# A change to a kernel

A Trainium2 kernel in Tile for eight cores. Each change is traced through the code before it is run; then its result is given, and at the end why.

## The inputs

From the reference program:

~~~python
kernel_name = 'mk_prb_d2_jaxref_r4_4eaf77'
~~~

The reference program's inputs, by name, type and shape, before any split over the cores:

~~~text
L0_attn_x: bfloat16 [8, 512, 256]
L0_attn_W_qkv: bfloat16 [256, 768]
L0_attn_b_qkv: bfloat16 [768]
L0_ffn_centroids: bfloat16 [8, 256]
L0_ffn_ln_g: bfloat16 [8, 256]
L0_ffn_ln_b: bfloat16 [8, 256]
L0_ffn_w1: bfloat16 [8, 1024, 256]
L0_ffn_b1: bfloat16 [8, 1024]
L0_ffn_w2: bfloat16 [8, 256, 1024]
L0_ffn_b2: bfloat16 [8, 256]
L1_attn_Wqkv_w: bfloat16 [768, 256]
L1_attn_Wqkv_b: bfloat16 [768]
L1_attn_conv_w: bfloat16 [256, 256, 3]
L1_attn_conv_b: bfloat16 [256]
L1_attn_out_w: bfloat16 [256, 256]
L1_attn_out_b: bfloat16 [256]
L1_ffn_U1: bfloat16 [256, 64]
L1_ffn_V1: bfloat16 [64, 1024]
L1_ffn_b1: bfloat16 [1024]
L1_ffn_U2: bfloat16 [1024, 64]
L1_ffn_V2: bfloat16 [64, 256]
L1_ffn_b2: bfloat16 [256]
~~~

## The kernel

This version passes the check below. Parts that the changes do not touch are left out, as marked.

~~~python
import struct
from concourse import mybir
import concourse.bass as bass
F32 = mybir.dt.float32
BF = mybir.dt.bfloat16
I32 = mybir.dt.int32
U32 = mybir.dt.uint32
F16 = mybir.dt.float16
AF = mybir.ActivationFunctionType
ALU = mybir.AluOpType
AX = mybir.AxisListType
NEG = -1e30
SHIFT0 = 30.0
CAP = 112
# ... lines 15 to 22 stand in the diff
def fill(eng, ap, bits):
    return eng.memset(ap.bitcast(F32), struct.unpack("<f", struct.pack("<HH", bits, bits))[0])
B_ONE, B_M30 = 0x3F80, 0xC1F0
def bcast(ap, n):
    return ap.unsqueeze(2).to_broadcast([ap.shape[0], ap.shape[1], n])
class Plan:
    def __init__(self, pools):
        self.free = dict(P=0.0, V=0.0, A=0.0, G=0.0)
        self.slots = {k: [0.0] * n for k, n in pools.items()}
        self.count = {k: 0 for k in pools}
        self.done = {}
        self.items = []
    def add(self, name, fn, deps=(), after=(), pe=0.0, post=(), pool=None, prio=0, lat=0.0):
        self.items.append((name, fn, tuple(deps), tuple(after), pe, tuple(post), pool, prio, lat))
    def start(self, it):
        name, fn, deps, after, pe, post, pool, prio, lat = it
        t = 0.0
# ... lines 40 to 47 stand in the diff
        while self.items:
            best = []
            for i, it in enumerate(self.items):
                if all(d in self.done for d in it[2]) and all(d in self.done for d in it[3]):
                    best.append((self.start(it), -it[7], i))
            lo = min(b[0] for b in best)
            t, _, i = min((b for b in best if b[0] <= lo + 0.2), key=lambda b: (b[1], b[2]))
            name, fn, deps, after, pe, post, pool, prio, lat = self.items.pop(i)
            fn()
            if pe:
                t += pe + 0.03
                self.free["P"] = t
            for e, d in post:
# ... lines 61 to 68 stand in the diff
    PE, V, A, G = nc.tensor, nc.vector, nc.scalar, nc.gpsimd
    out = outs[0]
    lp = nc.allow_low_precision("bf16 tiles")
    lp.__enter__()
    order = tc.manual_schedule(engines={mybir.EngineType.PE, mybir.EngineType.DVE, mybir.EngineType.Activation, mybir.EngineType.Pool})
    order.__enter__()
    def nosync(later, earlier):
        tc.add_manual_dep(
            later.ins, earlier.ins.name,
            mybir.DependencyInfo(mybir.DependencyClass.NoSync, mybir.DependencyReason.DATA),
            reason="order")
# ... lines 80 to 88 stand in the diff
        nc.sync.dma_start(out=x[:, 0:2, :], in_=xin[:, 0:2, :])
        nc.scalar.dma_start(out=x[:, 2:4, :], in_=xin[:, 2:4, :])
        cen = cp.tile([8, 256], BF, name="cen")
        nc.sync.dma_start(out=cen[:], in_=ins["L0_ffn_centroids"][:, :])
        w0 = cp.tile([128, 2, 768], BF, name="w0")
        nc.scalar.dma_start(out=w0[:], in_=ins["L0_attn_W_qkv"].rearrange("(k p) n -> p k n", p=128))
# ... lines 95 to 101 stand in the diff
                in_=src.rearrange("(g h d) -> g h d", g=n, h=4))
# ... lines 103 to 113 stand in the diff
        nc.sync.dma_start(out=rows[R_LB:R_LB + 2, :], in_=ins["L0_ffn_ln_b"][bass.ds(pid, 1), :].rearrange("e (k p) -> (e k) p", p=128))
        nc.sync.dma_start(out=rows[R_B1:R_B1 + 8, :], in_=ins["L0_ffn_b1"][bass.ds(pid, 1), :].rearrange("e (k p) -> (e k) p", p=128))
        def row_bc(name, src):
            t = cp.tile([128, 256], BF, name=name)
# ... lines 118 to 120 left out
        w1n = cp.tile([128, 8, 256], BF, name="w1n")
        nc.sync.dma_start(out=w1n[:], in_=ins["L0_ffn_w1"][bass.ds(pid, 1), :, :].rearrange("e (t p) d -> p (e t) d", p=128))
        w2n = cp.tile([128, 2, 1024], BF, name="w2n")
        nc.sync.dma_start(out=w2n[:], in_=ins["L0_ffn_w2"][bass.ds(pid, 1), :, :].rearrange("e (t p) f -> p (e t) f", p=128))
        b2e = row_bc("b2e", ins["L0_ffn_b2"][bass.ds(pid, 1), :].rearrange("e d -> (e d)"))
# ... lines 126 to 132 left out
        v1 = cp.tile([64, 1024], BF, name="v1")
# ... lines 134 to 149 left out
        ident = cp.tile([128, 128], BF, name="ident")
        G.affine_select(out=ident[:], in_=ones[:], pattern=[[1, 128]], compare_op=ALU.is_equal, fill=0.0, base=0, channel_multiplier=-1)
# ... lines 152 to 158 left out
        G.affine_select(out=earlier[:], in_=ones[:], pattern=[[1, 128]], compare_op=ALU.is_gt, fill=0.0, base=0, channel_multiplier=-1)
        slots = cp.tile([128, 8 * CAP], F16, name="slots")
        G.iota(slots[:], pattern=[[1, 8 * CAP]], base=0, channel_multiplier=0, allow_small_or_imprecise_dtypes=True)
        xT = wk.tile([128, 2, 512], BF, name="xT")
        vec = cp.tile([128, NR], F32, name="vec")
# ... lines 164 to 167 left out
        for hb in range(2):
            tp = ps_m.tile([128, 2, 256], BF, tag="m", name="tpr")
            for i in range(2):
                for k in range(2):
# ... lines 172 to 178 stand in the diff
            for t in (2 * hb, 2 * hb + 1):
                V.bn_stats(out=st[:, t, :], in_=x[:, t, :])
# ... lines 181 to 183 left out
        V.tensor_scalar(out=ve[:], in0=mv[:, :, 1], scalar1=EPS, scalar2=None, op0=ALU.add)
        ve2 = wk.tile([128, 4], F32, name="ve2")
        V.tensor_scalar(out=ve2[:], in0=mv[:, :, 1], scalar1=1.0 + EPS, scalar2=EPS * EPS, op0=ALU.mult, op1=ALU.add)
        rstd = wk.tile([128, 4], F32, name="rstd")
        G.tensor_tensor(out=rstd[:], in0=ve[:], in1=mhalf[:], op=ALU.pow)
        s2 = wk.tile([128, 4], F32, name="s2")
# ... lines 190 to 196 stand in the diff
            for k in range(2):
                PE.matmul(pr[:, t, :], lhsT=xT[:, k, t * 128:(t + 1) * 128], rhs=cT[:, k, :], start=(k == 0), stop=(k == 1))
        csum = wk.tile([128, 8], F32, name="csum")
        V.tensor_copy(csum[:], pcs[:])
        aff = wk.tile([128, 4, 8], F32, name="aff")
        muc = wk.tile([128, 4, 8], F32, name="muc")
        V.tensor_tensor(out=muc[:], in0=bcast(mv[:, :, 0], 8), in1=csum[:].unsqueeze(1).to_broadcast([128, 4, 8]), op=ALU.mult)
        V.tensor_tensor(out=aff[:], in0=pr[:], in1=muc[:], op=ALU.subtract)
        mx = wk.tile([128, 4], F32, name="mx")
        V.tensor_reduce(out=mx[:], in_=aff[:], axis=AX.X, op=ALU.max)
        eq = wk.tile([128, 4, 8], F32, name="eq")
        V.tensor_tensor(out=eq[:], in0=aff[:], in1=bcast(mx[:], 8), op=ALU.is_equal)
        xn = wk.tile([128, 4, 256], BF, name="xn")
        nmr = wk.tile([128, 4], F32, name="nmr")
        V.scalar_tensor_tensor(out=nmr[:], in0=mv[:, :, 0], scalar=-1.0, in1=rstd[:], op0=ALU.mult, op1=ALU.mult)
        for t in range(2):
            A.activation(out=xn[:, t, :], in_=x[:, t, :], func=AF.Identity, bias=nmr[:, t:t + 1], scale=rstd[:, t:t + 1])
        V.tensor_tensor(out=eq[:], in0=eq[:], in1=desc[:], op=ALU.mult)
        cm = wk.tile([128, 4], F32, name="cm")
        V.tensor_reduce(out=cm[:], in_=eq[:], axis=AX.X, op=ALU.max)
        oh = wk.tile([128, 4, 8], BF, name="oh")
        V.tensor_tensor(out=oh[:], in0=desc[:], in1=bcast(cm[:], 8), op=ALU.is_equal)
# ... lines 219 to 221 left out
        tp = ps_m.tile([128, 2, 512], BF, tag="m", name="tpx")
# ... lines 223 to 235 left out
        V.tensor_scalar(out=hn[:, 0, :], in0=x[:, 0, :], scalar1=mv[:, 0, 0:1], scalar2=s2[:, 0:1], op0=ALU.subtract, op1=ALU.mult)
        pos = wk.tile([128, 4, 8], F32, name="pos")
        V.tensor_tensor(out=pos[:], in0=pc[:], in1=oh[:], op=ALU.mult)
        ixs = wk.tile([128, 4], F32, name="ixs")
        V.tensor_reduce(out=ixs[:], in_=pos[:], axis=AX.X, op=ALU.add)
        S = wk.tile([128, 4, 8, CAP], BF, tag="b1", name="S")
# ... lines 242 to 249 left out
        kT = wk.tile([128, 4, 512], BF, name="kT0")
        def proj0(g, ek=V, eq_=A):
# ... lines 252 to 263 left out
        def projv(t):
            p = ps_m.tile([128, 256], F32, tag="m", name="pv")
            for k in range(2):
                PE.matmul(p[:], lhsT=xnT[:, k, t * 128:(t + 1) * 128], rhs=w0[:, k, 512:768], start=(k == 0), stop=(k == 1))
            V.tensor_tensor(out=v32[:, t, :, 0:16], in0=p[:].rearrange("p (h d) -> p h d", d=16), in1=bv0[:].rearrange("p (h d) -> p h d", d=16), op=ALU.add)
# ... lines 269 to 281 left out
        with tc.collective(replica_groups=ALL8, shared_outs=[recv[:]], sems=1) as cc:
            inc = cc.remote_dma_broadcast_einops(
                recv.rearrange("p r k c -> p r (k c)"), disp.rearrange("p s k c -> p s (k c)"),
                remote_sem=cc.sems[0], rearrange="R P S F -> S P R F")
            cc.wait_inc(cc.sems[0], inc, acquire=[recv[:]])
        zl = wk.tile([128, 4], F32, name="zl")
        V.tensor_tensor(out=zl[:], in0=mx[:], in1=rstd[:], op=ALU.mult)
        alpha = wk.tile([128, 4], F32, name="alpha")
        A.activation(out=alpha[:], in_=zl[:], func=AF.Tanh, bias=0.0, scale=0.5)
        V.tensor_scalar(out=alpha[:], in0=alpha[:], scalar1=0.5, scalar2=0.5, op0=ALU.mult, op1=ALU.add)
        ixm = wk.tile([128, 4], F32, name="ixm")
        V.tensor_scalar(out=ixm[:], in0=ixs[:], scalar1=float(8 * CAP - 1), scalar2=None, op0=ALU.min)
# ... lines 294 to 296 left out
        w1T = wk.tile([128, 2, 1024], BF, name="w1T")
# ... lines 298 to 332 stand in the diff
        G.memset(hot[:, 0, 4:32], 1.0)
        spread = cp.tile([128, 2, 4, 2, 16], BF, name="spread")
        idq = ident.rearrange("p (c s) -> p c s", s=32)
# ... lines 336 to 338 left out
        ctx1 = wk.tile([128, 2, 514], BF, name="ctx1")
        G.memset(ctx1[:, :, 0:1], 0.0)
        G.memset(ctx1[:, :, 513:514], 0.0)
        obs = cp.tile([128, 256], F32, name="obs")
        G.tensor_tensor(out=obs[:], in0=ob[:], in1=fb2[:], op=ALU.add)
# ... lines 344 to 346 left out
        rh = wk.tile([128, 2, 8, CAP], BF, name="rh")
        hT = wk.tile([128, 8, 8, CAP], BF, tag="b2", name="hT")
# ... lines 349 to 364 stand in the diff
                o0[g] = ps_o.tile([128, 512], F32, tag="o", name="o0")
            for hh in range(4):
                PE.matmul(o0[g][32 * hh:32 * hh + 32, :], lhsT=v32[:, kt, 4 * g + hh, :], rhs=Ps0[g, kt, hh % 2][:, hh // 2, :],
                          start=(kt == 0), stop=(kt == 3), skip_group_check=True)
        def norm0(g):
            T = pp.tile([128, 16, 32], F32, tag="T0", bufs=2, name="T0")
            V.transpose(out=T[:], in_=o0[g][:].rearrange("p (j m) -> p m j", m=16))
            V.reciprocal(out=rd0[:, g, :], in_=T[:, :, 16])
            V.tensor_tensor(out=at[:, g, :].rearrange("p (m d) -> p m d", d=16), in0=T[:, :, 0:16], in1=bcast(rd0[:, g, :], 16), op=ALU.mult)
            G.tensor_tensor(out=rx[:, g, :], in0=rx[:, g, :], in1=at[:, g, :], op=ALU.add)
        def proj0_one(g, isq):
            p = ps_m.tile([128, 512], F32, tag="m", name="pqk")
            dst, off, bias = (qT, 0, R_Q0) if isq else (kT, 512, R_K0)
            for k in range(2):
# ... lines 379 to 395 stand in the diff
                         after=[("v0", g, kt - 1)] if kt else ([("v0", g - 1, 3)] if g else []), pe=640 * COL, prio=4)
            plan.add(("n0", g), lambda g=g: norm0(g), deps=[("v0", g, 3)], post=[("V", 1.3), ("G", 0.5)], prio=5)
        def ew1(k):
            tp = ps_m.tile([128, 8, 128], BF, tag="m", name="tw1")
            for f in range(8):
                PE.transpose(tp[:, f, :], w1n[:, f, k * 128:(k + 1) * 128], ident[:])
            V.tensor_copy(w1T[:, k, :], tp[:].rearrange("p f c -> p (f c)"))
        def ew2(h):
            tp = ps_m.tile([128, 4, 2, 128], BF, tag="m", name="tw2")
            for f in range(4):
                for k in range(2):
                    PE.transpose(tp[:, f, k, :], w2n[:, k, (4 * h + f) * 128:(4 * h + f + 1) * 128], ident[:])
            V.tensor_copy(w2T[:, 4 * h:4 * h + 4, :], tp[:].rearrange("p f k c -> p f (k c)"))
# ... lines 409 to 411 left out
        def ffn1(ch, f):
            p = ps_m.tile([128, 4, CAP], F32, tag="m", name="pf1")
            for k in range(2):
                PE.matmul(p[:], lhsT=w1T[:, k, f * 128:(f + 1) * 128], rhs=rh[:, k, ch * 4:ch * 4 + 4, :], start=(k == 0), stop=(k == 1))
            V.tensor_scalar(out=hT[:, f, ch * 4:ch * 4 + 4, :], in0=p[:], scalar1=vec[:, R_B1 + f:R_B1 + f + 1], scalar2=0.0, op0=ALU.add, op1=ALU.max)
        def ffn2(r):
            p = ps_m.tile([CAP, 256], F32, tag="m", name="pf2")
            for f in range(8):
                PE.matmul(p[:], lhsT=hT[:, f, r, :], rhs=w2T[:, f, :], start=(f == 0), stop=(f == 7))
            V.tensor_tensor(out=ysend[:, r, :], in0=p[:], in1=b2e[0:CAP, :], op=ALU.add)
        def send_back():
            yret3 = yret[:, :].rearrange("(r p) d -> p r d", p=CAP)
            with tc.collective(replica_groups=ALL8, shared_outs=[yret3], sems=1) as cc:
                inc = cc.remote_dma_broadcast_einops(
                    yret3, ysend[:], remote_sem=cc.sems[0], rearrange="R P S F -> S P R F")
                cc.wait_inc(cc.sems[0], inc, acquire=[yret3])
# ... lines 428 to 461 stand in the diff
                for i in range(2):
# ... lines 463 to 472 stand in the diff
        rs1 = wk.tile([128, 4], F32, name="rs1")
        xn1 = wk.tile([128, 4, 256], BF, name="xn1")
        xn1T = wk.tile([128, 2, 512], BF, name="xn1T")
        def l1_stats(t):
            V.scalar_tensor_tensor(out=x1[:, t, :], in0=yg[t][:], scalar=alpha[:, t:t + 1], in1=rx[:, t, :], op0=ALU.mult, op1=ALU.add)
            V.bn_stats(out=st1[:, t, :], in_=x1[:, t, :])
            V.bn_aggr(out=mv1[:, t, :], in_=st1[:, t, :])
        def l1_rstd(hb):
            a, b = 2 * hb, 2 * hb + 2
            V.tensor_scalar(out=ve1[:, a:b], in0=mv1[:, a:b, 1], scalar1=EPS, scalar2=None, op0=ALU.add)
            G.tensor_tensor(out=rs1[:, a:b], in0=ve1[:, a:b], in1=mhalf[:, a:b], op=ALU.pow)
        def l1_norm(t):
            V.tensor_scalar(out=xn1[:, t, :], in0=x1[:, t, :], scalar1=mv1[:, t, 0:1], scalar2=rs1[:, t:t + 1], op0=ALU.subtract, op1=ALU.mult)
        def l1_bias(t):
            G.tensor_tensor(out=x1[:, t, :], in0=x1[:, t, :], in1=obs[:], op=ALU.add)
        def l1_trans(hb):
            tp = ps_m.tile([128, 2, 256], BF, tag="m", name="tp1")
            for i in range(2):
# ... lines 491 to 516 stand in the diff
                                in1=bv1[:].rearrange("p (c b d) -> p c b d", b=2, d=16)[:, :, b, :], op=ALU.add)
        for t in range(4):
            plan.add(("x1", t), lambda t=t: l1_stats(t), deps=[("yg", t), ("n0", t)], post=[("V", 1.0)], prio=9)
        for hb in range(2):
            ts = (2 * hb, 2 * hb + 1)
            plan.add(("rs", hb), lambda hb=hb: l1_rstd(hb), deps=[("x1", t) for t in ts], post=[("V", 0.1), ("G", 0.6)], prio=9)
# ... lines 523 to 578 stand in the diff
                    acc[qb] = (ps_o.tile([128, 2, 256], F32, tag="o", name="num"), ps_o.tile([128, 256], F32, tag="o", name="den"))
                num, den = acc[qb]
                P = Ps[qb, g, pi, blk]
                for kt, c0, q0, n in segments(qb, blk):
                    fin = kt == (1 if qb == 0 else 3)
                    for dn in range(2):
                        for i, hh in enumerate(PAIRS[pi]):
                            h = 4 * g + hh
                            c, o, b = (h % 8) // 2, h // 8, h % 2
                            if dn == 0:
                                PE.matmul(num[32 * c:32 * c + 32, o, q0:q0 + n], lhsT=v4[:, kt, h // 2, b, :], rhs=P[:, i, c0:c0 + n],
# ... lines 590 to 595 left out
            def Fa(qb):
                num, den = acc[qb]
                denS = pp.tile([128, 256], F32, tag="denS", bufs=1, name="denS")
                A.copy(denS[:], den[:])
                numS = pp.tile([128, 2, 256], F32, tag="numS", bufs=2, name="numS")
                A.copy(numS[:], num[:])
                fin_[qb] = denS, numS
            def Fb(qb):
                rdn = pp.tile([128, 256], BF, tag="rdn", bufs=2, name="rdn")
                V.reciprocal(out=rdn[:], in_=fin_[qb][0][:])
                fin_[qb] += (rdn,)
            def Fc(qb):
                denS, numS, rdn = fin_[qb]
                lo = col0 + 256 * qb
                rb = ps_m.tile([128, 2, 256], F32, tag="m", name="rb")
                for o in range(2):
                    PE.matmul(rb[:, o, :], lhsT=spread[:, o].rearrange("p c b d -> p (c b d)"), rhs=rdn[:], start=True, stop=True)
# ... lines 613 to 630 stand in the diff
                    for pi in range(2):
# ... lines 632 to 661 stand in the diff
        def lr1():
            p = ps_m.tile([64, 512], F32, tag="m", name="pp1")
            for k in range(2):
                PE.matmul(p[:], lhsT=u1[:, k, :], rhs=xn1T[:, k, :], start=(k == 0), stop=(k == 1))
            V.tensor_copy(p1[:], p[:])
        def lr2(f):
            p = ps_m.tile([128, 512], F32, tag="m", name="ph1")
            PE.matmul(p[:], lhsT=v1[:, f * 128:(f + 1) * 128], rhs=p1[:], start=True, stop=True)
            A.activation(out=gl[:, f, :], in_=p[:], func=AF.Gelu_apprx_tanh, bias=vec[:, R_F1 + f:R_F1 + f + 1], scale=1.0)
        def lr3():
            p = ps_m.tile([64, 512], F32, tag="m", name="pq2")
# ... lines 673 to 682 stand in the diff
        attention(1, q2T, 1, ctx2, 0, lambda qb, j: [("conv", j)], [("lr2", 7)])
        xo = [wk.tile([128, 2, 256], BF, name=f"xo{qb}") for qb in range(2)]
        def outp(t):
            p = ps_m.tile([128, 256], F32, tag="m", name="po")
            for k in range(2):
                PE.matmul(p[:], lhsT=ctx2[:, k, t * 128:(t + 1) * 128], rhs=owt[:, k, :], start=(k == 0), stop=False)
            PE.matmul(p[:], lhsT=q2r[:, t * 128:(t + 1) * 128], rhs=v2[:], start=False, stop=True)
            V.tensor_tensor(out=xo[t // 2][:, t % 2, :], in0=p[:], in1=x1[:, t, :], op=ALU.add)
        def finish(qb):
            ev = every[qb]
            with tc.collective(replica_groups=ALL8, shared_outs=[ev[:]], sems=1) as cc:
                inc = cc.remote_dma_broadcast_einops(ev[:], xo[qb].rearrange("p a d -> p (a d)"), remote_sem=cc.sems[0], repeat="R p f -> S p R f")
                cc.wait_inc(cc.sems[0], inc, acquire=[ev[:]])
            ev4 = ev.rearrange("p r (t d) -> p r t d", d=256)
# ... lines 697 to 703 stand in the diff
    order.__exit__(None, None, None)
    lp.__exit__(None, None, None)
~~~

## The check

Each version is built for the chip and then run in the instruction-level simulator with its race detector on. The run must end, and the outputs must be finite and agree with the reference within bounds. A version can fail by a data race, a semaphore race, a deadlock, NaN or inf, wrong values, a read of memory that it has not written, or a refusal by the build. The simulator fills memory that was never written with NaN and refuses most reads of bytes that still belong to an earlier tile. Tile gives a tile its slot at its first write; tiles of one tag take their slots in the order in which the code first writes them, while other ready work may be reordered; a deadlock over slots is found when the kernel is built. The race detector takes semaphore waits and drains, with what follows from them, as order. Queue order serves between TensorE's matmuls and transposes, except in the row-tile case below; on another engine it does not order a compute instruction's write after an earlier compute instruction's read, whatever the distance. It also counts as data races, when nothing orders them, two engines on one PSUM bank and 32-partition quadrant, reads included; two matmuls from different row tiles of one tiling mode into one bank and quadrant; and two Pool instructions in which different Q7 cores both read or both write the same 16 partitions, the cores being counted from each operand's start partition. A wait on an engine's compute instruction covers its earlier compute instructions. Most reads of SBUF or PSUM bytes last written under another tensor's name are refused, padding included.

## Change 1, to the kernel above

~~~diff
--- before.py
+++ after.py
@@ -15,8 +15,7 @@
 ALL8 = [list(range(8))]
 PAIRS = ((0, 2), (1, 3))
 EPS = 1e-5
-R_LG, R_LB, R_B1, R_F1, R_Q0, R_K0, R_CV, R_Q1, R_K1, NR = 0, 2, 4, 12, 28, 32, 36, 39, 42, 45
-HG = ((0, 96), (96, 96), (192, 64))
+R_LG, R_LB, R_B1, R_F1, R_Q0, R_K0, R_K1, R_Q1, R_CV, NR = 0, 2, 4, 12, 28, 32, 36, 40, 44, 48
 NEG_BIG = 1e30
 def input_shard_spec():
     return {"L0_attn_x": (("core_a", "core_b", "hbm"), None, None)}
@@ -40,8 +39,9 @@
         for d in deps:
             t = max(t, self.done[d] + 0.12)
         if pool is not None:
-            sl = self.slots[pool]
-            t = max(t, sl[self.count[pool] % len(sl)] + 0.12)
+            sl = self.slots["m"]
+            for i in range(pool):
+                t = max(t, sl[(self.count["m"] + i) % len(sl)] + 0.12)
         eng = "P" if pe or not post else post[0][0]
         return max(t, self.free[eng])
     def run(self):
@@ -61,8 +61,9 @@
                 t = max(t + (0.12 if pe or e != post[0][0] else 0.0), self.free[e]) + d
                 self.free[e] = t
             if pool is not None:
-                self.slots[pool][self.count[pool] % len(self.slots[pool])] = t
-                self.count[pool] += 1
+                for _ in range(pool):
+                    self.slots["m"][self.count["m"] % len(self.slots["m"])] = t
+                    self.count["m"] += 1
             self.done[name] = t + lat
 def kernel(tc, ins, outs):
     nc = tc.nc
@@ -80,9 +81,8 @@
     with tc.sbuf_pool(name="cst", bufs=1) as cp, \
          tc.sbuf_pool(name="wk", bufs=1) as wk, \
          tc.sbuf_pool(name="pp", bufs=4) as pp, \
-         tc.psum_pool(name="ps_s", bufs=2) as ps_s, \
          tc.psum_pool(name="ps_o", bufs=2) as ps_o, \
-         tc.psum_pool(name="ps_m", bufs=2) as ps_m, \
+         tc.psum_pool(name="ps_m", bufs=6) as ps_m, \
          tc.tile_pool(name="dr", bufs=1, space=bass.MemoryType.DRAM) as dr:
         x = cp.tile([128, 4, 256], BF, name="x")
         xin = ins["L0_attn_x"][0].rearrange("(t p) d -> p t d", p=128)
@@ -95,7 +95,7 @@
         rows = cp.tile([NR, 128], BF, name="rows")
         fill(V, rows[:], 0)
         V.memset(rows[0:32, 16::32], -SHIFT0)
-        V.memset(rows[R_K0:R_K0 + 4, 16::32], 1.0)
+        V.memset(rows[R_K0:R_K0 + 8, 16::32], 1.0)
         def head_rows(eng, r0, src, n):
             eng.dma_start(
                 out=rows[r0:r0 + n, :].rearrange("g (h e) -> g h e", h=4)[:, :, 0:16],
@@ -103,11 +103,9 @@
         b0 = ins["L0_attn_b_qkv"]
         b1 = ins["L1_attn_Wqkv_b"]
         head_rows(nc.sync, R_Q0, b0[0:512], 8)
-        for r0, off in ((R_Q1, 0), (R_K1, 256)):
-            nc.sync.dma_start(out=rows[r0:r0 + 3, 0:96], in_=b1[off:off + 288].rearrange("(j c) -> j c", c=96))
-        cvb = ins["L1_attn_conv_b"]
-        nc.sync.dma_start(out=rows[R_CV:R_CV + 2, 0:96], in_=cvb[0:192].rearrange("(j c) -> j c", c=96))
-        nc.sync.dma_start(out=rows[R_CV + 2:R_CV + 3, 0:64], in_=cvb[192:256].rearrange("(j c) -> j c", c=64))
+        head_rows(nc.sync, R_Q1, b1[0:256], 4)
+        head_rows(nc.sync, R_K1, b1[256:512], 4)
+        head_rows(nc.sync, R_CV, ins["L1_attn_conv_b"][0:256], 4)
         nc.sync.dma_start(out=rows[R_F1:R_F1 + 8, :], in_=ins["L1_ffn_b1"].rearrange("(k p) -> k p", p=128))
         pid = nc.sync.partition_id()
         nc.sync.dma_start(out=rows[R_LG:R_LG + 2, :], in_=ins["L0_ffn_ln_g"][bass.ds(pid, 1), :].rearrange("e (k p) -> (e k) p", p=128))
@@ -172,7 +170,7 @@
                     PE.transpose(tp[:, k, i * 128:(i + 1) * 128], x[:, 2 * hb + i, k * 128:(k + 1) * 128], ident[:])
             A.copy(xT[:, :, hb * 256:(hb + 1) * 256], tp[:])
             if hb == 0:
-                tpc = ps_s.tile([128, 2, 8], BF, tag="s", name="tpc")
+                tpc = ps_m.tile([128, 2, 8], BF, tag="m", name="tpc")
                 for k in range(2):
                     PE.transpose(tpc[:, k, :], cen[:, k * 128:(k + 1) * 128], ident[0:8, 0:8])
                 A.copy(cT[:], tpc[:])
@@ -190,7 +188,7 @@
         glast_const = G.tensor_tensor(out=s2[:], in0=ve2[:], in1=mhalf[:], op=ALU.pow)
         for k in range(2):
             G.tensor_copy(wp0[:, k, :, 0:16], w0[:, k, 0:512].rearrange("p (h d) -> p h d", d=16))
-        pcs = ps_s.tile([128, 8], F32, tag="s", name="pcs")
+        pcs = ps_m.tile([128, 8], F32, tag="m", name="pcs")
         for k in range(2):
             PE.matmul(pcs[:], lhsT=ones[:], rhs=cT[:, k, :], start=(k == 0), stop=(k == 1))
         for t in range(4):
@@ -298,35 +296,26 @@
         w2T = wk.tile([128, 8, 256], BF, name="w2T")
         rx = wk.tile([128, 4, 256], F32, name="rx")
         G.tensor_tensor(out=rx[:], in0=x[:], in1=xn[:], op=ALU.add)
-        hmask = cp.tile([128, 6], F32, name="hmask")
-        hm2 = cp.tile([128, 6], F32, name="hm2")
-        G.memset(hmask[:], 1.0)
-        G.affine_select(out=hmask[:], in_=hmask[:], pattern=[[-16, 6]], compare_op=ALU.is_ge, fill=0.0, base=0, channel_multiplier=1)
-        G.affine_select(out=hmask[:], in_=hmask[:], pattern=[[16, 6]], compare_op=ALU.is_ge, fill=0.0, base=15, channel_multiplier=-1)
-        G.memset(hm2[:], 1.0)
-        G.affine_select(out=hm2[:], in_=hm2[:], pattern=[[-1, 6]], compare_op=ALU.is_equal, fill=0.0, base=-96, channel_multiplier=1)
-        G.tensor_tensor(out=hmask[:], in0=hmask[:], in1=hm2[:], op=ALU.add)
-        q1T = wk.tile([128, 3, 512], BF, name="q1T")
-        k1T = wk.tile([128, 3, 512], BF, name="k1T")
-        q2T = wk.tile([128, 3, 512], BF, name="q2T")
-        kz1 = wk.tile([128, 16, 512], BF, name="kz1")
-        fill(G, q1T[64:128], 0)
-        fill(G, k1T[64:128], B_ONE)
-        fill(G, q2T[64:128], 0)
+        q1T = wk.tile([128, 4, 512], BF, name="q1T")
+        k1T = wk.tile([128, 4, 512], BF, name="k1T")
+        q2T = wk.tile([128, 4, 512], BF, name="q2T")
+        wp1 = cp.tile([128, 2, 32, 32], BF, name="wp1")
+        wp1f = wp1.rearrange("p k h e -> p k (h e)")
+        fill(G, wp1[:, :, :, 16:32], 0)
+        cwp = cp.tile([128, 3, 2, 16, 32], BF, name="cwp")
+        cwpf = cwp.rearrange("p a k h e -> p a k (h e)")
+        fill(G, cwp[:, :, :, :, 16:32], 0)
         v4 = cp.tile([128, 4, 8, 2, 32], BF, name="v4")
         fill(G, v4[:], 0)
-        negT = cp.tile([128, 128], BF, name="negT")
-        fill(G, negT[:], 0)
-        G.affine_select(out=negT[:], in_=negT[:], pattern=[[1, 128]], compare_op=ALU.is_ge, fill=NEG, base=0, channel_multiplier=-1)
         negN = cp.tile([128, 512], BF, name="negN")
         fill(G, negN[:], 0)
         G.affine_select(out=negN[:, 384:512], in_=negN[:, 384:512], pattern=[[-1, 128]], compare_op=ALU.is_ge, fill=NEG, base=0, channel_multiplier=1)
         nident = cp.tile([128, 128], BF, name="nident")
         G.tensor_scalar(out=nident[:], in0=ident[:], scalar1=-1.0, scalar2=None, op0=ALU.mult)
         junk = [cp.tile([128, 512], BF, name=f"junk{i}") for i in range(4)]
-        mpad = cp.tile([128, 2, 2, 3, 32], F32, name="mpad")
-        mpb = cp.tile([128, 2, 2, 3, 32], BF, name="mpb")
-        G.memset(mpad[:], 0.0)
+        mpad = cp.tile([128, 2, 2, 4, 4], F32, name="mpad")
+        mpb = cp.tile([128, 2, 2, 4, 128], BF, name="mpb")
+        fill(G, mpb[:], 0)
         hot = cp.tile([128, 4, 32], BF, name="hot")
         G.memset(hot[:], 1.0)
         G.affine_select(out=hot[:], in_=hot[:], pattern=[[1, 4], [-1, 32]], compare_op=ALU.is_equal, fill=0.0, base=0, channel_multiplier=0)
@@ -349,16 +338,17 @@
         ysend = wk.tile([CAP, 8, 256], BF, name="ysend")
         yret = nc.dram_tensor("yret", [8 * CAP, 256], BF, kind="Internal")
         yg = [wk.tile([128, 256], BF, name=f"yg{t}") for t in range(4)]
-        plan = Plan({"s": 2, "m": 2})
-        COL = 0.512e-3
+        plan = Plan({"m": 6})
+        COL = 0.6e-3
         Ps0, o0 = {}, {}
         def score0(g, kt, pi):
-            s = ps_s.tile([128, 2, 512], F32, tag="s", name="s0")
+            ss = [ps_m.tile([128, 512], F32, tag="m", name="s0") for _ in range(2)]
             for i, hh in enumerate(PAIRS[pi]):
-                PE.matmul(s[:, i, :], lhsT=kT[32 * hh:32 * hh + 32, g, kt * 128:(kt + 1) * 128],
+                PE.matmul(ss[i][:], lhsT=kT[32 * hh:32 * hh + 32, g, kt * 128:(kt + 1) * 128],
                           rhs=qT[32 * hh:32 * hh + 32, g, :], start=True, stop=True)
             P = pp.tile([128, 2, 512], BF, tag="P", bufs=6, name="P0")
-            A.activation(out=P[:], in_=s[:], func=AF.Exp, bias=0.0, scale=1.0)
+            for i in range(2):
+                A.activation(out=P[:, i, :], in_=ss[i][:], func=AF.Exp, bias=0.0, scale=1.0)
             Ps0[g, kt, pi] = P
         def value0(g, kt):
             if kt == 0:
@@ -379,17 +369,17 @@
                 PE.matmul(p[:], lhsT=wp0f[:, k, off + g * 128: off + (g + 1) * 128], rhs=xnT[:, k, :], start=(k == 0), stop=(k == 1))
             V.tensor_scalar(out=dst[:, g, :], in0=p[:], scalar1=vec[:, bias + g:bias + g + 1], scalar2=None, op0=ALU.add)
         for t in range(4):
-            plan.add(("projv", t), lambda t=t: projv(t), pe=512 * COL, post=[("V", 0.45)], pool="m", prio=9)
+            plan.add(("projv", t), lambda t=t: projv(t), pe=512 * COL, post=[("V", 0.45)], pool=1, prio=9)
         for g in (2, 3):
             for q in (0, 1):
-                plan.add(("proj0", g, q), lambda g=g, q=q: proj0_one(g, q), pe=1024 * COL, post=[("V", 0.6)], pool="m", prio=2)
+                plan.add(("proj0", g, q), lambda g=g, q=q: proj0_one(g, q), pe=1024 * COL, post=[("V", 0.6)], pool=1, prio=2)
         prev = None
         for g in range(4):
             for kt in range(4):
                 for pi in range(2):
                     plan.add(("s0", g, kt, pi), lambda g=g, kt=kt, pi=pi: score0(g, kt, pi),
                              deps=[("proj0", g, q) for q in (0, 1)] if g >= 2 else [], after=[prev] if prev else [],
-                             pe=600 * COL, post=[("A", 1.27)], pool="s", prio=3)
+                             pe=600 * COL, post=[("A", 0.95)], pool=2, prio=3)
                     prev = ("s0", g, kt, pi)
                 plan.add(("v0", g, kt), lambda g=g, kt=kt: value0(g, kt),
                          deps=[("s0", g, kt, 0), ("s0", g, kt, 1), ("projv", kt)] + ([("n0", g - 2)] if g >= 2 else []),
@@ -428,34 +418,34 @@
         def gather(t):
             G.indirect_dma_start(out=yg[t][:], out_offset=None, in_=yret[:, :], in_offset=bass.IndirectOffsetOnAxis(ap=ixi[t][:], axis=0))
         for k in range(2):
-            plan.add(("ew1", k), lambda k=k: ew1(k), pe=0.65, post=[("V", 0.7)], pool="m", prio=6)
+            plan.add(("ew1", k), lambda k=k: ew1(k), pe=0.65, post=[("V", 0.7)], pool=1, prio=6)
         for h in range(2):
-            plan.add(("ew2", h), lambda h=h: ew2(h), pe=0.65, post=[("V", 0.7)], pool="m", prio=1)
+            plan.add(("ew2", h), lambda h=h: ew2(h), pe=0.65, post=[("V", 0.7)], pool=1, prio=1)
         plan.add("recv", lambda: None, lat=5.0, prio=10)
         plan.add("rh", scale_recv, deps=["recv"], post=[("V", 1.2)], prio=7)
         for ch in range(2):
             for f in range(8):
-                plan.add(("f1", ch, f), lambda ch=ch, f=f: ffn1(ch, f), deps=["rh", ("ew1", 0), ("ew1", 1)], pe=896 * COL, post=[("V", 0.55)], pool="m", prio=7)
+                plan.add(("f1", ch, f), lambda ch=ch, f=f: ffn1(ch, f), deps=["rh", ("ew1", 0), ("ew1", 1)], pe=896 * COL, post=[("V", 0.55)], pool=1, prio=7)
             for r in range(4 * ch, 4 * ch + 4):
-                plan.add(("f2", r), lambda r=r: ffn2(r), deps=[("f1", ch, f) for f in range(8)] + [("ew2", 0), ("ew2", 1)], pe=2048 * COL, post=[("V", 0.35)], pool="m", prio=7)
+                plan.add(("f2", r), lambda r=r: ffn2(r), deps=[("f1", ch, f) for f in range(8)] + [("ew2", 0), ("ew2", 1)], pe=2048 * COL, post=[("V", 0.35)], pool=1, prio=7)
         plan.add("ret", send_back, deps=[("f2", r) for r in range(8)], post=[("G", 3.0)], prio=8)
         for t in range(4):
             plan.add(("yg", t), lambda t=t: gather(t), deps=["ret"], after=[("yg", t - 1)] if t else [], post=[("G", 1.0)], lat=2.2, prio=8)
-        wt1 = wk.tile([128, 2, 768], BF, name="wt1")
-        cwt = wk.tile([128, 3, 2, 256], BF, name="cwt")
+        wt1 = wk.tile([128, 2, 256], BF, name="wt1")
         owt = wk.tile([128, 2, 256], BF, name="owt")
         cw3 = cwn.rearrange("p t (i k) -> p t i k", k=3)
         def tq1(k):
             tp = ps_m.tile([128, 6, 128], BF, tag="m", name="tq1")
             for i in range(6):
                 PE.transpose(tp[:, i, :], wq1[:, i, k * 128:(k + 1) * 128], ident[:])
-            V.tensor_copy(wt1[:, k, :], tp[:].rearrange("p i c -> p (i c)"))
+            V.tensor_copy(wp1[:, k, :, 0:16], tp[:, 0:4, :].rearrange("p i (h d) -> p (i h) d", d=16))
+            V.tensor_copy(wt1[:, k, :], tp[:, 4:6, :].rearrange("p i c -> p (i c)"))
         def tcw(tap):
             tp = ps_m.tile([128, 2, 2, 128], BF, tag="m", name="tcw")
             for k in range(2):
                 for i in range(2):
                     PE.transpose(tp[:, k, i, :], cw3[:, i, k * 128:(k + 1) * 128, tap], ident[:])
-            V.tensor_copy(cwt[:, tap], tp[:].rearrange("p k i c -> p k (i c)"))
+            V.tensor_copy(cwp[:, tap, :, :, 0:16], tp[:].rearrange("p k i (h d) -> p k (i h) d", d=16))
         def tow():
             tp = ps_m.tile([128, 2, 2, 128], BF, tag="m", name="tow")
             for k in range(2):
@@ -463,10 +453,10 @@
                     PE.transpose(tp[:, k, i, :], own[:, i, k * 128:(k + 1) * 128], ident[:])
             V.tensor_copy(owt[:], tp[:].rearrange("p k i c -> p k (i c)"))
         for k in range(2):
-            plan.add(("tq1", k), lambda k=k: tq1(k), pe=0.5, post=[("V", 0.5)], pool="m", prio=1)
+            plan.add(("tq1", k), lambda k=k: tq1(k), pe=0.5, post=[("V", 0.5)], pool=1, prio=1)
         for tap in range(3):
-            plan.add(("tcw", tap), lambda tap=tap: tcw(tap), pe=0.35, post=[("V", 0.35)], pool="m")
-        plan.add("tow", tow, pe=0.35, post=[("V", 0.35)], pool="m")
+            plan.add(("tcw", tap), lambda tap=tap: tcw(tap), pe=0.35, post=[("V", 0.35)], pool=1)
+        plan.add("tow", tow, pe=0.35, post=[("V", 0.35)], pool=1)
         st1 = wk.tile([128, 4, 6], F32, name="st1")
         mv1 = wk.tile([128, 4, 2], F32, name="mv1")
         ve1 = wk.tile([128, 4], F32, name="ve1")
@@ -491,26 +481,18 @@
                 for k in range(2):
                     PE.transpose(tp[:, k, i * 128:(i + 1) * 128], xn1[:, 2 * hb + i, k * 128:(k + 1) * 128], ident[:])
             A.copy(xn1T[:, :, hb * 256:(hb + 1) * 256], tp[:])
-        def l1_qk(hb, j):
-            c, n = HG[j]
+        def l1_qk(hb, g):
             hs = slice(hb * 256, (hb + 1) * 256)
             p = ps_m.tile([128, 2, 256], F32, tag="m", name="pqk1")
-            for i, off in ((0, 256), (1, 0)):
+            for i, off in ((0, 512), (1, 0)):
                 for k in range(2):
-                    PE.matmul(p[0:n, i, :], lhsT=wt1[:, k, off + c:off + c + n], rhs=xn1T[:, k, hs], start=(k == 0), stop=(k == 1))
-            V.tensor_scalar(out=k1T[0:n, j, hs], in0=p[0:n, 0, :], scalar1=vec[0:n, R_K1 + j:R_K1 + j + 1], scalar2=None, op0=ALU.add)
-            A.activation(out=q1T[0:n, j, hs], in_=p[0:n, 1, :], func=AF.Identity, bias=vec[0:n, R_Q1 + j:R_Q1 + j + 1], scale=1.0)
-        def l1_keyz(hb, h, eng):
-            j, i = h // 6, h % 6
-            hs = slice(hb * 256, (hb + 1) * 256)
-            if eng == "A":
-                A.activation(out=kz1[:, h, hs], in_=k1T[:, j, hs], func=AF.Copy, bias=0.0, scale=hmask[:, i:i + 1])
-            else:
-                (V if eng == "V" else G).tensor_scalar(out=kz1[:, h, hs], in0=k1T[:, j, hs], scalar1=hmask[:, i:i + 1], scalar2=None, op0=ALU.mult)
+                    PE.matmul(p[:, i, :], lhsT=wp1f[:, k, off + g * 128:off + (g + 1) * 128], rhs=xn1T[:, k, hs], start=(k == 0), stop=(k == 1))
+            V.tensor_scalar(out=k1T[:, g, hs], in0=p[:, 0, :], scalar1=vec[:, R_K1 + g:R_K1 + g + 1], scalar2=None, op0=ALU.add)
+            A.activation(out=q1T[:, g, hs], in_=p[:, 1, :], func=AF.Identity, bias=vec[:, R_Q1 + g:R_Q1 + g + 1], scale=1.0)
         def l1_v(t):
             p = ps_m.tile([128, 256], F32, tag="m", name="pv1")
             for k in range(2):
-                PE.matmul(p[:], lhsT=xn1T[:, k, t * 128:(t + 1) * 128], rhs=wt1[:, k, 512:768], start=(k == 0), stop=(k == 1))
+                PE.matmul(p[:], lhsT=xn1T[:, k, t * 128:(t + 1) * 128], rhs=wt1[:, k, :], start=(k == 0), stop=(k == 1))
             for b in range(2):
                 V.tensor_tensor(out=v4[:, t, :, b, b * 16:b * 16 + 16],
                                 in0=p[:].rearrange("p (c b d) -> p c b d", b=2, d=16)[:, :, b, :],
@@ -523,56 +505,55 @@
             for t in ts:
                 plan.add(("xn1", t), lambda t=t: l1_norm(t), deps=[("rs", hb)], post=[("V", 0.32)], prio=9)
                 plan.add(("x1b", t), lambda t=t: l1_bias(t), deps=[("xn1", t)], post=[("G", 0.5)], prio=-1)
-            plan.add(("xT1", hb), lambda hb=hb: l1_trans(hb), deps=[("xn1", t) for t in ts], pe=0.3, post=[("A", 0.4)], pool="m", prio=9)
-            for j in range(3):
-                plan.add(("qk1", hb, j), lambda hb=hb, j=j: l1_qk(hb, j), deps=[("xT1", hb), ("tq1", 0), ("tq1", 1)], pe=1024 * COL, post=[("V", 0.39), ("A", 0.4)], pool="m", prio=9 - j)
-                for i in range(HG[j][1] // 16):
-                    e, d = (("V", 0.2), ("A", 0.45), ("V", 0.2))[i % 3]
-                    plan.add(("kz", hb, 6 * j + i), lambda hb=hb, j=j, i=i, e=e: l1_keyz(hb, 6 * j + i, e), deps=[("qk1", hb, j)], post=[(e, d)], prio=8 - j)
+            plan.add(("xT1", hb), lambda hb=hb: l1_trans(hb), deps=[("xn1", t) for t in ts], pe=0.3, post=[("A", 0.4)], pool=1, prio=9)
+            for g in range(4):
+                plan.add(("qk1", hb, g), lambda hb=hb, g=g: l1_qk(hb, g), deps=[("xT1", hb), ("tq1", 0), ("tq1", 1)], pe=1024 * COL, post=[("V", 0.39), ("A", 0.4)], pool=1, prio=9 - g)
             for t in ts:
-                plan.add(("v1", t), lambda t=t: l1_v(t), deps=[("xT1", hb), ("tq1", 0), ("tq1", 1)], pe=512 * COL, post=[("V", 0.8)], pool="m", prio=4)
+                plan.add(("v1", t), lambda t=t: l1_v(t), deps=[("xT1", hb), ("tq1", 0), ("tq1", 1)], pe=512 * COL, post=[("V", 0.8)], pool=1, prio=4)
         nR = [0]
         def attention(a, qsrc, which, ctxT, col0, qdeps, sdeps):
             acc, Ps = {}, {}
-            def R(h, ts):
-                j, i = h // 6, h % 6
-                sn = ps_m.tile([128, 512], F32, tag="m", name="sn")
-                c = 0
+            def R(g, pi, ts):
                 segs = []
                 for t in ts:
-                    segs.append((t, c, 128 * (t + 1)))
-                    c += 128 * (t + 1)
+                    segs.append((t, 128 * t, 128 * (t + 1)) if len(ts) > 1 else (t, 0, 128 * (t + 1)))
+                sn = [ps_m.tile([128, 512], F32, tag="m", name="sn") for _ in range(2)]
                 for t, c0, n in segs:
-                    PE.matmul(sn[:, c0:c0 + n], lhsT=qsrc[:, j, t * 128:(t + 1) * 128], rhs=kz1[:, h, 0:n], start=True, stop=True, skip_group_check=True)
-                for t, c0, n in segs:
-                    V.tensor_tensor_reduce(out=junk[nR[0] % 4][:, 0:n], in0=sn[:, c0:c0 + n], in1=negN[:, 512 - n:512], scale=1.0, scalar=-3e38,
-                                           op0=ALU.add, op1=ALU.max, accum_out=mpad[:, which, t % 2, j, i:i + 1])
-                    nR[0] += 1
-            def M(j):
-                V.tensor_copy(mpb[:, which, :, j, :], mpad[:, which, :, j, :])
-            def Q(qb, j):
+                    for i, hh in enumerate(PAIRS[pi]):
+                        PE.matmul(sn[i][:, c0:c0 + n], lhsT=qsrc[32 * hh:32 * hh + 32, g, t * 128:(t + 1) * 128],
+                                  rhs=k1T[32 * hh:32 * hh + 32, g, 0:n], start=True, stop=True, skip_group_check=True)
+                for i, hh in enumerate(PAIRS[pi]):
+                    for t, c0, n in segs:
+                        V.tensor_tensor_reduce(out=junk[nR[0] % 4][:, 0:n], in0=sn[i][:, c0:c0 + n], in1=negN[:, 512 - n:512], scale=1.0, scalar=-3e38,
+                                               op0=ALU.add, op1=ALU.max, accum_out=mpad[:, which, t % 2, g, hh:hh + 1])
+                        nR[0] += 1
+            def M(g):
+                V.tensor_copy(mpb[:, which, :, g, 16::32], mpad[:, which, :, g, :])
+            def Q(qb, g):
                 p = ps_m.tile([128, 256], F32, tag="m", name="pqa")
+                PE.matmul(p[:], lhsT=ident[:], rhs=qsrc[:, g, qb * 256:(qb + 1) * 256], start=True, stop=False, skip_group_check=True)
                 for qt in range(2):
-                    PE.matmul(p[96:128, qt * 128:(qt + 1) * 128], lhsT=mpb[:, which, qt, j, :], rhs=nident[:], start=True, stop=True)
-                A.copy(qsrc[96:128, j, qb * 256:(qb + 1) * 256], p[96:128, :])
+                    PE.matmul(p[:, qt * 128:(qt + 1) * 128], lhsT=mpb[:, which, qt, g, :], rhs=nident[:], start=False, stop=True, skip_group_check=True)
+                A.copy(qsrc[:, g, qb * 256:(qb + 1) * 256], p[:])
             def segments(qb, blk):
                 if qb == 0:
                     return [(0, 0, 0, 256), (1, 256, 128, 128)]
                 return [(0, 0, 0, 256), (1, 256, 0, 256)] if blk == 0 else [(2, 0, 0, 256), (3, 256, 128, 128)]
             def S(qb, g, pi, blk):
                 segs = segments(qb, blk)
-                diag = qb == 0 or blk == 1
                 w = segs[-1][1] + segs[-1][3]
-                s = ps_s.tile([128, 2, 512], F32, tag="s", name="s1")
-                for i, hh in enumerate(PAIRS[pi]):
-                    h = 4 * g + hh
-                    for kt, c0, q0, n in segs:
-                        PE.matmul(s[:, i, c0:c0 + n], lhsT=kz1[:, h, kt * 128:(kt + 1) * 128],
-                                  rhs=qsrc[:, h // 6, qb * 256 + q0:qb * 256 + q0 + n], start=True, stop=not diag, skip_group_check=True)
-                        if diag:
-                            PE.matmul(s[:, i, c0:c0 + 128], lhsT=ident[:], rhs=negT[:], start=False, stop=True, skip_group_check=True)
-                P = pp.tile([128, 2, 512], BF, tag="P", bufs=6, name="P1")
-                A.activation(out=P[:, :, 0:w], in_=s[:, :, 0:w], func=AF.Exp, bias=0.0, scale=0.25)
+                ss = [ps_m.tile([128, 512], F32, tag="m", name="s1") for _ in range(2)]
+                for kt, c0, q0, n in segs:
+                    for i, hh in enumerate(PAIRS[pi]):
+                        PE.matmul(ss[i][:, c0:c0 + n], lhsT=k1T[32 * hh:32 * hh + 32, g, kt * 128:(kt + 1) * 128],
+                                  rhs=qsrc[32 * hh:32 * hh + 32, g, qb * 256 + q0:qb * 256 + q0 + n], start=True, stop=True, skip_group_check=True)
+                P = pp.tile([128, 2, 512], BF, tag="P", bufs=8, name="P1")
+                for i in range(2):
+                    A.activation(out=P[:, i, 0:w], in_=ss[i][:, 0:w], func=AF.Exp, bias=0.0, scale=0.25)
+                if qb == 0 or blk == 1:
+                    d = P[:].rearrange("p i (b c) -> p i b c", b=2)[:, :, :, 0:128]
+                    for i in range(2):
+                        G.affine_select(out=d[:, i], in_=d[:, i], pattern=[[0, 2], [1, 128]], compare_op=ALU.is_ge, fill=0.0, base=0, channel_multiplier=-1)
                 Ps[qb, g, pi, blk] = P
             def N(qb, g, pi, blk):
                 if qb not in acc:
@@ -613,18 +594,18 @@
                 V.tensor_tensor(out=ctxT[:, :, lo:lo + 256], in0=numS[:], in1=rb[:], op=ALU.mult)
             lastR = []
             for qb in range(2):
-                for j in range(3):
+                for g in range(4):
                     rs = []
-                    for h in range(6 * j, min(6 * j + 6, 16)):
+                    for pi in range(2):
                         for ts in ([(0, 1)] if qb == 0 else [(2,), (3,)]):
                             n = sum(128 * (t + 1) for t in ts)
-                            plan.add((a, "R", h, ts), lambda h=h, ts=ts: R(h, ts), deps=[("kz", hb, h) for hb in range(qb + 1)] + qdeps(qb, j), after=lastR,
-                                     pe=n * COL + 0.03, post=[("V", n * 1.04e-3 + 0.08 * len(ts))], pool="m", prio=3)
-                            rs.append((a, "R", h, ts))
-                            lastR = [(a, "R", h, ts)]
-                    plan.add((a, "M", qb, j), lambda j=j: M(j), deps=rs, after=[(a, "Q", qb - 1, j)] if qb else [], post=[("V", 0.1)], prio=6)
-                    plan.add((a, "Q", qb, j), lambda qb=qb, j=j: Q(qb, j), deps=[(a, "M", qb, j)], pe=0.2, post=[("A", 0.3)], pool="m", prio=6)
-                    lastR = lastR + [(a, "M", qb, j)]
+                            plan.add((a, "R", g, pi, ts), lambda g=g, pi=pi, ts=ts: R(g, pi, ts), deps=qdeps(qb, g), after=lastR,
+                                     pe=n * COL + 0.05, post=[("V", 2 * (n * 1.04e-3 + 0.07 * len(ts)))], pool=2, prio=5)
+                            rs.append((a, "R", g, pi, ts))
+                            lastR = [(a, "R", g, pi, ts)]
+                    plan.add((a, "M", qb, g), lambda g=g: M(g), deps=rs, after=[(a, "Q", qb - 1, g)] if qb else [], post=[("V", 0.08)], prio=6)
+                    plan.add((a, "Q", qb, g), lambda qb=qb, g=g: Q(qb, g), deps=[(a, "M", qb, g)], pe=512 * COL, post=[("A", 0.3)], pool=1, prio=6)
+                    lastR = lastR + [(a, "M", qb, g)]
             lastS, lastN = list(sdeps), []
             for qb in range(2):
                 for g in range(4):
@@ -632,30 +613,31 @@
                         for blk in range(qb + 1):
                             u = (qb, g, pi, blk)
                             w = 384 if qb == 0 or blk == 1 else 512
-                            mk = 0 if qb == 1 and blk == 0 else 512
-                            plan.add((a, "S") + u, lambda u=u: S(*u), deps=[(a, "Q", qb, j) for j in {4 * g // 6, (4 * g + 3) // 6}], after=lastS,
-                                     pe=(2 * w + mk) * COL, post=[("A", 0.22 + 2 * w / 960)], pool="s", prio=4)
+                            post = [("A", 2 * (0.03 + w * 0.87e-3))]
+                            if qb == 0 or blk == 1:
+                                post.append(("G", 0.6))
+                            plan.add((a, "S") + u, lambda u=u: S(*u), deps=[(a, "Q", qb, g)], after=lastS,
+                                     pe=w * COL + 0.05, post=post, pool=2, prio=3)
                             lastS = [(a, "S") + u]
                             plan.add((a, "N") + u, lambda u=u: N(*u), deps=[(a, "S") + u, ("v1", 2 * qb), ("v1", 2 * qb + 1)] + ([(a, "Fa", qb - 1)] if qb else [("n0", 3), (0, "Fa", 1)] if a else [("n0", 3)]),
-                                     after=lastN, pe=w * COL + 0.1, prio=5)
+                                     after=lastN, pe=w * COL + 0.1, prio=4)
                             lastN = [(a, "N") + u]
-                plan.add((a, "Fa", qb), lambda qb=qb: Fa(qb), deps=lastN, post=[("A", 1.1)], prio=7)
-                plan.add((a, "Fb", qb), lambda qb=qb: Fb(qb), deps=[(a, "Fa", qb)], post=[("V", 1.67)], prio=2)
-                plan.add((a, "Fc", qb), lambda qb=qb: Fc(qb), deps=[(a, "Fb", qb)], pe=512 * COL, post=[("V", 0.6)], pool="m", prio=6)
+                plan.add((a, "Fa", qb), lambda qb=qb: Fa(qb), deps=lastN, post=[("A", 0.8)], prio=7)
+                plan.add((a, "Fb", qb), lambda qb=qb: Fb(qb), deps=[(a, "Fa", qb)], post=[("V", 1.67)], prio=4)
+                plan.add((a, "Fc", qb), lambda qb=qb: Fc(qb), deps=[(a, "Fb", qb)], pe=512 * COL, post=[("V", 0.6)], pool=1, prio=6)
             return lastS
         e1 = attention(0, q1T, 0, ctx1, 1, lambda qb, j: [("qk1", qb, j)], [])
-        def conv(j):
-            c, m = HG[j]
-            p = ps_s.tile([128, 2, 512], F32, tag="s", name="pcv")
+        def conv(g, lo, hi):
+            p = ps_m.tile([128, 512], F32, tag="m", name="pcv")
             n = 0
             for tap in range(3):
                 for k in range(2):
-                    PE.matmul(p[0:m, 0, :], lhsT=cwt[:, tap, k, c:c + m], rhs=ctx1[:, k, tap:tap + 512], start=(n == 0), stop=(n == 5))
+                    PE.matmul(p[:, lo:hi], lhsT=cwpf[:, tap, k, g * 128:(g + 1) * 128], rhs=ctx1[:, k, lo + tap:hi + tap], start=(n == 0), stop=(n == 5))
                     n += 1
-            V.tensor_scalar(out=q2T[0:m, j, :], in0=p[0:m, 0, :], scalar1=vec[0:m, R_CV + j:R_CV + j + 1], scalar2=None, op0=ALU.add)
-        for j in range(3):
-            plan.add(("conv", j), lambda j=j: conv(j), deps=[(0, "Fc", 0), (0, "Fc", 1), ("tcw", 0), ("tcw", 1), ("tcw", 2)], after=e1,
-                     pe=6 * 512 * COL, post=[("V", 0.6)], pool="s", prio=5)
+            V.tensor_scalar(out=q2T[:, g, lo:hi], in0=p[:, lo:hi], scalar1=vec[:, R_CV + g:R_CV + g + 1], scalar2=None, op0=ALU.add)
+        for g in range(4):
+            plan.add(("conv", g), lambda g=g: conv(g, 0, 512), deps=[(0, "Fc", 0), (0, "Fc", 1), ("tcw", 0), ("tcw", 1), ("tcw", 2)],
+                     pe=6 * 512 * COL, post=[("V", 0.6)], pool=1, prio=5)
         p1 = wk.tile([64, 512], BF, name="p1")
         gl = wk.tile([128, 8, 512], BF, tag="b1", name="gl")
         q2r = wk.tile([64, 512], BF, name="q2r")
@@ -673,10 +655,10 @@
             for f in range(8):
                 PE.matmul(p[:], lhsT=u2[:, f, :], rhs=gl[:, f, :], start=(f == 0), stop=(f == 7))
             V.tensor_copy(q2r[:], p[:])
-        plan.add("lr1", lr1, deps=[("xT1", 0), ("xT1", 1)], pe=1024 * COL, post=[("V", 0.55)], pool="m")
+        plan.add("lr1", lr1, deps=[("xT1", 0), ("xT1", 1)], pe=1024 * COL, post=[("V", 0.55)], pool=1)
         for f in range(8):
-            plan.add(("lr2", f), lambda f=f: lr2(f), deps=["lr1"], after=[(0, "Fa", 1)] + ([("lr2", f - 1)] if f else []), pe=512 * COL, post=[("A", 0.6)], pool="m", prio=4)
-        plan.add("lr3", lr3, deps=[("lr2", f) for f in range(8)], pe=4096 * COL, post=[("V", 0.55)], pool="m", prio=-1)
+            plan.add(("lr2", f), lambda f=f: lr2(f), deps=["lr1"], after=[(0, "Fa", 1)] + ([("lr2", f - 1)] if f else []), pe=512 * COL, post=[("A", 0.6)], pool=1, prio=4)
+        plan.add("lr3", lr3, deps=[("lr2", f) for f in range(8)], pe=4096 * COL, post=[("V", 0.55)], pool=1, prio=-1)
         ctx2 = wk.tile([128, 2, 512], BF, name="ctx2")
         every = [wk.tile([128, 8, 512], BF, tag=f"b{i + 2}", name=f"every{i}") for i in range(2)]
         outr = out.rearrange("r (t p) d -> p r t d", p=128)
@@ -697,7 +679,7 @@
             for i in range(2):
                 (nc.sync, nc.scalar)[i if qb else 0].dma_start(out=outr[:, :, 2 * qb + i, :], in_=ev4[:, :, i, :])
         for t in range(4):
-            plan.add(("po", t), lambda t=t: outp(t), deps=[(1, "Fc", t // 2), "lr3", "tow", ("x1b", t)], pe=768 * COL, post=[("V", 0.35)], pool="m", prio=3)
+            plan.add(("po", t), lambda t=t: outp(t), deps=[(1, "Fc", t // 2), "lr3", "tow", ("x1b", t)], pe=768 * COL, post=[("V", 0.35)], pool=1, prio=3)
         for qb in range(2):
             plan.add(("fin", qb), lambda qb=qb: finish(qb), deps=[("po", 2 * qb), ("po", 2 * qb + 1)], post=[("G", 3.0)], prio=3)
         plan.run()
~~~

### Trace

**1. Hunks.**
- Constants: `HG` goes; row bases become `R_K1=36`, `R_Q1=40`, `R_CV=44`, `NR=48`.
- `Plan`: `pool` becomes a count of "m" slots.
- PSUM pools: `ps_s` goes, `ps_m` becomes 6.
- `rows`: a memset over 8 rows and three `head_rows` loads.
- `tpc` and `pcs` move to `ps_m`.
- Masks, `kz1` and `negT` go; `q1T/k1T/q2T` become 4 groups; `wp1`, `cwp` and a new `mpad/mpb` come in.
- `score0`, R and S use two one-bank tiles each; P1 asks for `bufs=8`.
- - `tq1`, `tcw`, `l1_qk` and `conv` use padded heads, `l1_v` the smaller `wt1`; `l1_keyz` goes.
- R, M, Q, S and their plan entries are rewritten; S masks with `G.affine_select`.

**2. PSUM space.** Before, `s` was [128,2,512] F32, two banks, two slots: 4 banks, plus 2 and 2 makes 8. Now 6 + 2 = 8. `sn`, `ss[i]`, `pcv` and `pqk1` each take 512 F32, one bank. It fits. Whether an unprinted line still names `ps_s` (the making of `pr` and `pc` is left out) cannot be seen.

**3. Bias rows.** `rows[0:32, 16::32] = -SHIFT0` covers Q0 at 28..31. `rows[32:40, 16::32] = 1.0` covers K0 at 32..35 and K1 at 36..39, starting at partition 32. Q1 (40..43) and CV (44..47) keep 0 at column 16. `head_rows` writes columns 0:16 of each 32; `b1[0:256]` is 4·4·16. So padded row 16 is 1 in keys and 0 in queries, as Q needs.

**4. Weights.** `wp1[:, k, :, 0:16]` takes `tp[:, 0:4, :]`: 4·8 = 32 heads of 16, query heads first, keys from head 16, flat offset 512; `l1_qk` uses `((0, 512), (1, 0))`. The last key slice is 512+384..1024, in bounds. `wt1` takes i=4,5, the values. `cwp` per tap and k holds 2·8 = 16 heads; `conv` reads slices up to 512. Columns 16:32 are zeroed by `fill(G, ...)` before the plan. Every byte read is written under its own name.

**5. `l1_qk` evacuation.** V reads `p[:, 0, :]` and A reads `p[:, 1, :]` in one 2 KiB bank. Is that a bank race? Within one tensor Tile serializes same-bank accesses from two engines, so the two reads are ordered. All 128 partitions and four groups get written, which covers the removed `fill(G, q1T[64:128])`.

**6. Row tiles.** In R, `hh` 0 and 2 are row tiles at partitions 0 and 64. Do two row tiles meet in one bank? `sn[i]` is one tile per `hh`, and both t segments in it share that row tile; S and `score0` do likewise with `ss[i]`. The Trainium skill's PSUM page says different row tiles must not share a bank at once; here they have distinct live slots, and a reused slot first waits for its A or V reader. That holds.

**7. R by hand.** qb=0, ts=(0,1): segments (0,0,128) and (1,128,256), columns 0:128 and 128:384, disjoint. ts=(2,): (2,0,384). ts=(3,): (3,0,512). `negN[:, 512-n:512]` puts the triangle on the last 128 keys. Accumulators go to `mpad[..., t % 2, g, hh]`; after both `pi` all 2·4 entries for g are written, so M reads nothing unwritten although the memset of `mpad` is gone. M writes `mpb[..., 16::32]`, columns 16, 48, 80, 112; the rest is zero from the fill.

**8. Q.** The first matmul, `start=True`, covers 256 columns of the bank with `ident` × q; the two others, `start=False`, add `-mpb` transposed to each half. The bits set by the first make the others accumulate, as the PSUM page describes. Row 32·hh+16 becomes −max, times key row 1: a shift. q itself passes exactly through bf16. R for a given t reads q before Q changes it, since Q depends on M and M on `rs`.

**9. S and the mask.** qb=0: kt=0 at columns 0:256 with q 0..255; kt=1 at 256:384 with q 128..255. The view `(b c)`, b=2, `0:128`, is exactly columns 0:128 and 256:384, the two diagonal blocks. `[[0, 2], [1, 128]]` with multiplier −1 keeps query ≥ key. For qb=1, blk=1 the layout is the same; blk=0 is unmasked. Future keys may exceed the max, but exp at scale 0.25 overflows only beyond a raw excess of about 350, and the select replaces rather than multiplies. A writes 0:384, G touches only those, and N reads only segment columns. Both Pool instructions start at partition 0 over all 128, so each core stays on its own partitions.

**10. Slots of P.** `P0` asks for `bufs=6`, `P1` for `bufs=8` under tag "P". How the builder resolves two values is unknown. The run-ahead of S over N matters: the Plan does not model P. Could A stall on a P slot whose N stands behind it? N for qb=1 needs `(a, "Fa", 0)`, and `Fa` starts at A's free time while S starts at slot times, so `Fa` can lose to S when only S remains.

**11. Running that out.** For qb=1 each S needs `(a, "Q", 1, g)`, which needs four R of about 0.94 and 1.2 µs on V: about 4.3 µs per g against about 3.4 µs of A for its four S. For qb=0, R takes about 2.2 µs per g against 1.5 µs of A. V is the slower side, so A has idle time during the first qb=1 round and `Fa(0)` fits before the first qb=1 S. Few P are held, nearer 4 than 8, so even 6 would serve. `("v1", t)` has priority 4 against 3 for S and earlier dependencies. `("n0", 3)` needs the last `s0`, which win ties with S by index and should be issued earlier. The estimate is not exact.

**12. "m" slots.** Each item issues its matmuls and then its readers at once, and pairs are first written in creation order (`s0` i=0,1; R and S inner loop i=0,1). At most two are needed of six. No item holds a slot for a later item's matmul, apart from the P wait of step 10.

**13. conv.** `after=e1` goes, but both `(0, "Fc", ·)` dependencies remain, so ctx1 is complete; reads reach column 513. The edge columns are zeroed by memset.

**14. SBUF.** Gone: `kz1` 16 KiB, `cwt` 3 KiB, 2 KiB of `wt1`, and small ones. Added: `wp1` 4, `cwp` 6, `q/k/q2` 3, `mpb` about 3, P 4 KiB. The net is a decrease.

**15. Weighing.** No certain fault is found. The riskiest new access is the in-place `G.affine_select` on P between A's exp and N; its closing line is the 0:128 / 256:384 view matching `segments`. The remaining danger is a slot deadlock on tag "P" or a builder check on differing `bufs`. The forecast is a pass.

Verdict before the run: it passes the check (chance of passing: 73 in 100).

### Result

The version was refused by the build.

~~~text
AssertionError: In a pool, same tags must have the same bufs, align_bytes and offset, but bufs 8 != 6 or align_bytes 32 != 32 or offset None != None for P
~~~

## Trying a fix

Step 10 of the trace found this: for tag P in pool `pp`, 8 is the `bufs` of `P1`, 6 that of the earlier `P0`; `align_bytes` and `offset` agree. Both need one count. Raising `P0` keeps the change's eight slots. No other printed tag differs.

~~~diff
--- before.py
+++ after.py
@@ -347,5 +347,5 @@
                 PE.matmul(ss[i][:], lhsT=kT[32 * hh:32 * hh + 32, g, kt * 128:(kt + 1) * 128],
                           rhs=qT[32 * hh:32 * hh + 32, g, :], start=True, stop=True)
-            P = pp.tile([128, 2, 512], BF, tag="P", bufs=6, name="P0")
+            P = pp.tile([128, 2, 512], BF, tag="P", bufs=8, name="P0")
             for i in range(2):
                 A.activation(out=P[:, i, :], in_=ss[i][:], func=AF.Exp, bias=0.0, scale=1.0)
~~~

Both tiles now name 8, so the refusal goes. Eight slots of 2 KiB take 16 KiB per partition, 4 KiB more than before the change, against 16 KiB freed by `kz1` alone. More slots cannot make a wait of S on N tighter. The build stopped before scheduling, so a slot deadlock, a race on the masked P or wrong values could still show; the trace gives grounds against each, and a pass is likelier. Chance of passing: 77 in 100.

The patched version produced NaN or inf.

~~~text
concourse.bass_interp.WorkerFailure: Worker process crashed during simulation: 1 (exit code 1), 2 (exit code 1), 3 (exit code 1), 4 (exit code 1), 5 (exit code 1), 6 (exit code 1), 7 (exit code 1), 8 (exit code 1)
Worker 1 raised bass_rust.NonfiniteError: dt.float32@s1_1170_set:[[512, 128], [1, 384]]_acted has 2 nonfinite elements, 0.004069010416666666%
(The other workers' errors are in this exception's `raised`, and on stderr.)
~~~

### A second try, on top of the first

The first fault is gone; one it hid now shows. Worker 1 stops on a float32 activation result of tile `s1` over 128 by 384, with 2 nonfinite elements: `w` is 384, a block with diagonals. Two of 49152 points to overflow, not unwritten memory. The change dropped `negT`, whose matmul put NEG on future keys before the exp; now `G.affine_select` clears them after it. The shift is the max over allowed keys only, so an early query, with few keys, can meet a future key over 355 raw above it, and 0.25 times that overflows exp. Step 9 saw the bound but trusted the later select. The repair must bound masked scores before exp. Clamping at 300 leaves allowed scores, near or below 0, untouched, and avoids a full-row matmul beside row tiles in one bank.

~~~diff
--- before.py
+++ after.py
@@ -548,4 +548,8 @@
                         PE.matmul(ss[i][:, c0:c0 + n], lhsT=k1T[32 * hh:32 * hh + 32, g, kt * 128:(kt + 1) * 128],
                                   rhs=qsrc[32 * hh:32 * hh + 32, g, qb * 256 + q0:qb * 256 + q0 + n], start=True, stop=True, skip_group_check=True)
+                if qb == 0 or blk == 1:
+                    for i in range(2):
+                        sd = ss[i][:].rearrange("p (b c) -> p b c", b=2)[:, :, 0:128]
+                        V.tensor_scalar(out=sd, in0=sd, scalar1=300.0, scalar2=None, op0=ALU.min)
                 P = pp.tile([128, 2, 512], BF, tag="P", bufs=8, name="P1")
                 for i in range(2):
~~~

The clamped view is columns 0:128 and 256:384, where all future keys lie; exp of at most 75 is finite in float32 and BF, and the select then writes 0. V reads and writes one F32 PSUM operand between the matmuls and A, ordered by Tile, and the plan's order stays as built. Left are an unseen race and numeric bounds; an overflow on allowed keys would mean a wrong shift, unlikely with 2 elements. Chance of passing: 80 in 100.

The patched version passed the check.

The run confirms that one slot count for the tag, together with the clamp, gives finite outputs without a reported race; it was not run on a chip. The patch cures both faults and keeps the change's two tiles and its select. It gives up A's direct start after the matmuls in diagonal blocks, with two more V instructions per such `S` that the plan's `post` does not count. By the printed code the elements that the clamp is meant to lower are future keys, which the select then sets to 0. So the clamp makes the exp's own result finite, which is what the check stopped on, and is not meant to change what `N` reads. A mask added before the exp is another place to mend.

## Why change 1 failed

Tiles of one tag in one pool share one set of slots, so every request must name the same `bufs`, as the message's rule states. Before the change both lines read `bufs=6`, and that agreement protected them.

The second fault has its own rule: under this check an activation's result that is discarded later must still be finite when it is computed, since the simulator stopped on the nonfinite result of the activation, before the select could replace it. The row maximum subtracted in `Q` covers allowed keys only, so nothing bounds the scores of the others. Before the change the matmul of `negT` lowered them before the exp. The select that replaced it comes after the exp. The line `V.tensor_scalar(out=sd, in0=sd, scalar1=300.0, scalar2=None, op0=ALU.min)` supplies the bound again.

The trace in hindsight. Step 10 reached the deciding pair of counts but left open how the builder resolves it; step 15 named "a builder check on differing `bufs`" as a remaining danger and still ranked a pass first. The printed code held enough suspicion: one tag shares one set of slots, the diff altered only one of the two requests, and every other repeated tag in the printed lines keeps one count.

Step 9 held the second fault as well. It wrote that future keys may exceed the maximum and gave the excess at which the exp overflows, about 350, then relied on "the select replaces rather than multiplies". That saves the final value, not the exp's own result, and no line bounded the excess.

The deadlock on "P" weighed in steps 10 and 11 did not occur in the patched version, which has eight slots; whether six would serve was not run. The in-place `G.affine_select`, which step 15 called the riskiest access, raised no race there.

To carry over. When a change alters `bufs` on a tile whose tag is requested elsewhere in the same pool, compare every request of that tag: the builder refuses two that differ in `bufs`, `align_bytes` or `offset`. When a mask moves from before an exp to after it, show what bounds the masked inputs from above: to pass this check the exp's own result must be finite, even where a later select discards it.
